# A change to a kernel

A Trainium2 kernel in Tile for eight cores. Each change is traced through the code before it is run; then its result is given, and at the end why.

## The inputs

From the reference program:

~~~python
kernel_name = 'mk_cond_resid_d4_seqx_r4_5e9815'
~~~

The reference program's inputs, by name, type and shape, before any split over the cores:

~~~text
x: bfloat16 [64, 64, 256]
cond_1024: bfloat16 [64, 256]
L0_cond_Wx: bfloat16 [256, 256]
L0_cond_Wh: bfloat16 [256, 256]
L0_cond_b: bfloat16 [256]
L1_cond_WQ_w: bfloat16 [256, 1024]
L1_cond_WQ_b: bfloat16 [1024]
L1_cond_WK_w: bfloat16 [256, 1024]
L1_cond_WK_b: bfloat16 [1024]
L1_cond_WV_w: bfloat16 [256, 1024]
L1_cond_WV_b: bfloat16 [1024]
L1_cond_WO_w: bfloat16 [1024, 256]
L1_cond_WO_b: bfloat16 [256]
L2_cond_Wx: bfloat16 [256, 1024]
L2_cond_Wh: bfloat16 [256, 1024]
L2_cond_b: bfloat16 [1024]
L3_cond_Wx: bfloat16 [256, 256]
L3_cond_Wh: bfloat16 [256, 256]
L3_cond_b: bfloat16 [256]
~~~

## The kernel

This version passes the check below. Parts that the changes do not touch are left out, as marked.

~~~python
import bisect
from concourse import mybir
from concourse.masks import make_identity
F = mybir.dt.float32
B = mybir.dt.bfloat16
AF = mybir.ActivationFunctionType
OP = mybir.AluOpType
AX = mybir.AxisListType
ET = mybir.EngineType
T = 64
NB = 8
ABLK = [(8 * i, 8 * i + 8) for i in range(8)]
OBLK = [(0, 16), (16, 32), (32, 48), (48, 56), (56, 60), (60, 62), (62, 63), (63, 64)]
S3 = [0, 4, 8, 16, 24, 32, 40, 48, 52, 56, 58, 60, 61, 62, 63, 64]
LAT = {("P", "A"): .178, ("P", "D"): .178, ("A", "P"): .175, ("A", "D"): .153, ("A", "A"): .2, ("A", "G"): .18,
       ("D", "P"): .15, ("D", "A"): .137, ("D", "D"): .132, ("D", "G"): .17, ("G", "P"): .2, ("G", "D"): .2,
       ("G", "A"): .2, ("G", "G"): .2, ("P", "P"): 0.0, ("P", "G"): .2}
class Plan:
    def __init__(self, nbank):
        self.busy = {e: [] for e in "PADG"}
        self.wr = {}
        self.rd = {}
        self.xb = {}
        self.banks = [[] for _ in range(nbank)]
        self.ops = []
        self.log = None
    def ready(self, key, t):
        self.wr[key] = (t, None)
    def when(self, eng, dur, r=(), w=(), x=None, after=0.0, pad=0.0):
        lat = lambda e: 0.0 if e is None else LAT[(e, eng)] + (pad if e != eng or eng in "AD" else 0.0)
        t = after
        for k in r:
            if k in self.wr:
                e, en = self.wr[k]
                t = max(t, e + lat(en))
        for k in w:
            if k in self.wr:
                e, en = self.wr[k]
                t = max(t, e + (lat(en) if en != eng else 0.0))
            for en, e in self.rd.get(k, {}).items():
                t = max(t, e + (lat(en) if en != eng else 0.0))
        return self.fit(eng, t, dur, x)
    def op(self, eng, dur, fn, r=(), w=(), x=None, after=0.0, pad=0.0):
        t = self.when(eng, dur, r, w, x, after, pad)
        e = t + dur
        iv = self.busy[eng]
        bisect.insort(iv, (t, e))
        undo = [(iv, (t, e))]
        if x:
            lst = self.xb.setdefault(x, [])
            ent = (t, e, eng)
            bisect.insort(lst, ent)
            undo.append((lst, ent))
        sav = []
        for k in r:
            d = self.rd.setdefault(k, {})
            sav.append((d, eng, d.get(eng)))
            d[eng] = max(d.get(eng, 0.0), e)
        sw = []
        for k in w:
            sw.append((k, self.wr.get(k), self.rd.get(k)))
            self.wr[k] = (e, eng)
            self.rd[k] = {}
        rec = (t, len(self.ops), fn)
        self.ops.append(rec)
        if self.log is not None:
            self.log.append((undo, sav, sw))
        return t, e
    def fit(self, eng, t, dur, x):
        iv = self.busy[eng]
        while True:
            i = max(bisect.bisect_right(iv, (t, 1e9)) - 1, 0)
            while i < len(iv):
                s, e = iv[i]
                if e <= t:
                    i += 1
                elif s >= t + dur:
                    break
                else:
                    t = e
                    i += 1
            if not x:
                return t
            bump = None
            for s, e, en in self.xb.get(x, ()):
                if en == eng:
                    continue
                if t < e + LAT[(en, eng)] and t + dur + LAT[(eng, en)] > s:
                    bump = max(bump or 0.0, e + LAT[(en, eng)])
            if bump is None:
                return t
            t = bump
# ... lines 93 to 127 left out
PEC = [.000834]
def tp(n, cols):
    return n * max(.0272, cols * PEC[0] + .0025)
def ta(n, psum=True):
    return (.053 if psum else .095) + n * .000833
def td(n, fast=False):
    return .07 + n * (.00053 if fast else .00105)
def tg(n):
    return .09 + n * .0022
def input_shard_spec():
    s = ("core_a", "core_b", "hbm")
    return {"x": (s, None, None), "cond_1024": (s, None)}
def kernel(tc, ins, outs):
# ... lines 141 to 143 left out
    P = Plan(4)
    PEC[0] = .000834
    def mm(o, l, r, start=False):
        return pe.matmul(o, l, r, start=start, stop=True, skip_group_check=True)
    with (
        tc.tile_pool(name="cst", bufs=1) as cst,
        tc.psum_pool(name="pp", bufs=1) as pp,
    ):
        def sb(name, shape, dt):
            return cst.tile(shape, dt, name=name)
        every = [sb(f"every{b}", [128, 8, 256], B) for b in range(len(OBLK))]
        with tc.collective(replica_groups=[list(range(8))], shared_outs=[e[0:(b - a) * NB] for e, (a, b) in zip(every, OBLK)],
                           sems=len(OBLK)) as cc:
            BA = pp.tile([128, 4, 16 * NB], F, name="BA")
            BB = pp.tile([128, 4, 16 * NB], F, name="BB")
            GFO = pp.tile([128, 4, 16 * NB], F, name="GFO")
            CT = pp.tile([128, 2, 64], F, name="CT")
            AT = [pp.tile([128, 512], F, name=f"at{i}") for i in range(4)]
            b0 = sb("b0", [2, 128], B)
# ... lines 163 to 166 left out
            xv = ins["x"].rearrange("n (b t) d -> b t n d", b=4)
            def bload(eng, dst, nm):
                eng.dma_start(out=dst, in_=ins[nm].rearrange("(c p) -> c p", p=128))
            def xload(b):
                sp.dma_start(out=xr[:, b, :], in_=xv[b])
            def wload(eng, name, k, m):
                w = sb("w_" + name, [128, k, m], B)
                eng.dma_start(out=w[:], in_=ins[name].rearrange("(k p) m -> p k m", p=128))
                return w
# ... lines 176 to 180 left out
            I = sb("I", [128, 128], B)
            E2 = sb("E2", [128, 32], B)
            Kb = sb("Kb", [128, 8, T + 2, NB], B)
# ... lines 184 to 186 left out
            maskf = sb("maskf", [128, 8], F)
            mt = sb("mt", [128, 16, 8], F)
            Sel = sb("Sel", [128, 24, 2, 64], B)
            avx = sb("avx", [128, 8 * 130], B)
            H0, H2, H3 = (sb(n, [128, 2, T, 6, NB], B) for n in ("H0", "H2", "H3"))
            zz = sb("zz", [128, 512], B)
            with tc.manual_schedule():
                dve.memset(zz[:], 0.0)
                dve.memset(warm[:], 0.0)
                for _ in range(7):
                    mm(GFO[:], zz[:, 0:128], zz[:], start=True)
                make_identity(nc, I[:])
                W0x = wload(act, "L0_cond_Wx", 2, 256)
                W0h = wload(act, "L0_cond_Wh", 2, 256)
                bload(act, brow[boff["L3_cond_b"]:boff["L3_cond_b"] + 2, :], "L3_cond_b")
                act.activation(warm[:], warm[:], AF.Sigmoid)
                xload(0)
# ... lines 204 to 208 left out
                WK = wload(sp, "L1_cond_WK_w", 2, 1024)
                WQ = wload(sp, "L1_cond_WQ_w", 2, 1024)
                WV = wload(sp, "L1_cond_WV_w", 2, 1024)
                WO = wload(sp, "L1_cond_WO_w", 8, 256)
# ... lines 213 to 237 left out
            xT = sb("xT", [128, 2, T, NB], B)
            b0T = sb("b0T", [128, 2], B)
            bT = sb("bT", [128, 36], B)
            bF = sb("bF", [128, 36], F)
            cT = sb("cT", [128, 2, NB], B)
            X1, X2, X3, X4 = (sb(n, [128, 2, T, NB], B) for n in ("X1", "X2", "X3", "X4"))
            akx = sb("akx", [128, 8, NB, 2], B)
            Y = sb("Y", [128, 256], B)
            def two(name, shape, dt):
                return [sb(f"{name}{i}", shape, dt) for i in range(2)]
            Q_ = two("Q", [128, 8, 128], B)
            prod_ = two("prod", [128, 3, 8, 128], B)
            V_ = two("V", [128, 3, 8, 128], B)
            att_ = two("att", [128, 8, 128], B)
            SS_ = two("SS", [128, 4, 16], F)
            sm_ = two("sm", [128, NB, 16], F)
            mx_ = two("mx", [128, 16], F)
            sd_ = two("sd", [128, 4, 16], F)
            e1_ = two("e1", [128, 4, 16], F)
            e2_ = two("e2", [128, 4, 16], F)
            su_ = two("su", [128, 16], F)
            pT_ = two("pT", [128, 128], B)
            pax_ = two("pax", [128, NB, 16], B)
            PA_ = two("PA", [128, 128], B)
            gf_ = two("gf", [128, 2, 8], F)
            go_ = two("go", [128, 2, 8], F)
            xo_ = [sb(f"xo{b}", [128, 256], B) for b in range(len(OBLK))]
            for k, t in [("x0", 2.7), ("c", 3.4), ("b0", 4.2), ("W0x", 3.4), ("W0h", 4.1), ("b", 5.4), ("WK", 7.4), ("WQ", 9.0),
                         ("WV", 10.5), ("WO", 12.1), ("x1", 12.3), ("W2x", 13.9), ("W2h", 15.5), ("x2", 15.7), ("x3", 15.9), ("W3x", 16.3),
                         ("W3h", 16.7), ("I", 1.9), ("Sel", 9.7), ("mt", 4.2), ("avx", 10.7)]:
                P.ready(k, t)
            def bcast(t, off, n, w):
                return t[:, off:off + n].unsqueeze(2).broadcast_to([128, n, w])
            def at_group(steps, pad=.05):
                def place(t):
                    fill, s, e, last = [], None, 0.0, {}
                    for eng, dur, fn, r, w in steps:
                        aft = t
                        for en, x in last.items():
                            aft = max(aft, x + (LAT[(en, eng[0])] + pad if en == "P" and eng != "P" else 0.0))
                        if len(eng) > 1:
                            ends = [P.when(g, d, r, w, None, aft, pad) + d for g, d in zip(eng, dur)]
                            i = 0 if ends[0] <= ends[1] + .1 else 1
                            eng, dur, fn = eng[i], dur[i], fn[i]
                        a, b = P.op(eng, dur, (lambda fn=fn, fill=fill: fn(AT[fill[0]])), r, w, after=aft, pad=pad)
                        last[eng] = b
                        s = a if s is None else min(s, a)
                        e = max(e, b)
                    return s - .02, e + .2, fill
                P.group(place)
            def keys(nm, ts, *rest):
                return [(nm, t) + rest for t in ts]
            def xtrans(b):
                def f1(bk):
                    for c in range(2):
                        mm(bk[:, c * 128:(c + 1) * 128], xr[:, b, c * 128:(c + 1) * 128], I[:], start=(c == 0))
                def f2(bk):
                    dve.tensor_copy(xT[:, :, b * 16:(b + 1) * 16, :], bk[:, 0:256].rearrange("p (c t n) -> p c t n", c=2, n=NB))
                at_group([("P", .14, f1, [f"x{b}", "I"], []), ("D", td(256), f2, [], keys("xT", range(b * 16, b * 16 + 16)))])
            def rows_T(src, k, dst, key, dkey, nch=1):
                def f1(bk):
                    for c in range(nch):
                        mm(bk[:, c * k:(c + 1) * k], src[:, c * 128:(c + 1) * 128], I[0:k, 0:k], start=(c == 0))
                def f2(bk):
                    dve.tensor_copy(dst, bk[:, 0:nch * k])
                at_group([("P", .06, f1, [key, "I"], []), ("D", td(nch * k), f2, [], [dkey])])
            rows_T(crow, 8, cT[:].rearrange("p c n -> p (c n)"), "c", "cT", 2)
            xtrans(0)
            rows_T(b0, 2, b0T[:], "b0", "b0T")
            def ring(Pt, c0, nch, size, t0, t1):
                s = (t0 % size) * NB
                return Pt[:, c0:c0 + nch, s:s + (t1 - t0) * NB]
            def rkeys(R, ts):
                return [(R[4], t % R[2]) for t in ts]
            def reseed(R, bt, off, bk, t0, t1):
                Pt, c0, size, nch, nm = R
                P.op("D", td(nch * 8 * (t1 - t0)),
                     lambda: dve.tensor_copy(ring(Pt, c0, nch, size, t0, t1), bcast(bt, off, nch, (t1 - t0) * NB)),
                     [bk], rkeys(R, range(t0, t1)), x=nm[0], pad=.03)
            def proj(R, W, wk_, col, X, xk, t0, t1, coff=0):
                Pt, c0, size, _, nm = R
                def f():
                    for m in range(2):
                        for k in range(2):
                            mm(ring(Pt, c0 + coff + m, 1, size, t0, t1), W[:, k, col + m * 128:col + (m + 1) * 128], X[:, k, t0:t1, :])
                P.op("P", tp(4, (t1 - t0) * 8), f, [wk_] + keys(xk, range(t0, t1)), rkeys(R, range(t0, t1)), x=nm[0], pad=.03)
            def rec(R, W, wk_, col, Hs, hk, t, coff=0, pad=0.0, wide=6):
                Pt, c0, size, _, nm = R
                def f():
                    for m in range(2):
                        c = c0 + coff + m
                        e = (c * size + t % size + 1) * NB
                        n = 1 if t == 0 else min(wide, e // NB)
                        o = Pt[:].rearrange("p c w -> p (c w)")[:, e - n * NB:e]
                        for k in range(2):
                            mm(o, W[:, k, col + m * 128:col + (m + 1) * 128],
                               cT[:, k, :] if t == 0 else Hs[:, k, t - 1, 6 - n:6, :])
                P.op("P", tp(4, 8 * wide), f, [wk_, "cT" if t == 0 else (hk, t - 1), (hk, "z", t // 8), (nm, t % size)], [(nm, t % size, coff)], x=nm[0], pad=pad)
            R0 = (BA, 0, 16, 2, ("BA", 0))
            R3 = (BB, 0, 16, 2, ("BB", 0))
            RF = (GFO, 0, 16, 4, ("GFO", 0))
            RI = (BA, 2, 16, 2, ("BA", 2))
            RG = (BB, 2, 16, 2, ("BB", 2))
            def seed(R, bt, off, bk, start):
                Pt, c0, size, n, nm = R
                s_, _ = P.op("P", tp(1, n * 128), lambda: mm(Pt[:, c0:c0 + n, :], I[:], bcast(bt, off, n, 128), start=start),
                     [bk, "I"] + ([] if start else [nm[0]]), rkeys(R, range(16)) + ([nm[0]] if start else []), x=nm[0])
                if Pt is GFO:
                    P.gfo = [s_]
            l0n = [0]
            def l0_until(t):
                while l0n[0] <= min(t, T - 1):
# ... lines 350 to 352 left out
                    if s % 8 == 0:
                        if s >= 16:
                            reseed(R0, b0T, 0, "b0T", s, s + 8)
                        proj(R0, W0x, "W0x", 0, xT, "xT", s, s + 8)
                    rec(R0, W0h, "W0h", 0, H0, "H0", s, wide=4 if s < 9 else 6)
                    P.op("A", ta(16), lambda s=s: act.activation(H0[:, :, s, 5, :], ring(BA, 0, 2, 16, s, s + 1), AF.Tanh),
                         [(("BA", 0), s % 16, 0)], [("H0", s), (("BA", 0), s % 16)], x="BA")
                    l0n[0] += 1
            def cond_proj(W, wk_, nm, readers):
                def f(bk):
                    mm(bk[:, 0:64], I[:], bcast(bT, boff[nm], 8, NB), start=True)
                    for c in range(8):
                        for k in range(2):
                            mm(bk[:, c * 8:c * 8 + 8], W[:, k, c * 128:(c + 1) * 128], cT[:, k, :])
                at_group([("P", tp(17, 8), f, [wk_, "bT", "cT", "I"], [])] + readers)
            def a_setup_k():
                cond_proj(WK, "WK", "L1_cond_WK_b", [
                    ("D", td(128), lambda bk: dve.tensor_tensor(
                        akx[:].rearrange("p c n g -> p (c n) g"), bk[:, 0:64].unsqueeze(2).broadcast_to([128, 64, 2]),
                        E2[:, 0:2].unsqueeze(1).broadcast_to([128, 64, 2]), OP.mult), [], ["akx"])])
            def a_setup_v():
                def cp(bk, g):
                    q = slice(g * 64, (g + 1) * 64)
                    dst = avx[q, :].rearrange("p (c x) -> p c x", x=130)[:, :, 0:128].rearrange("p c (n h) -> p c n h", h=16)[:, :, :, g]
                    act.activation(dst, bk[q, 0:64].rearrange("p (c n) -> p c n", n=NB), AF.Copy)
                cond_proj(WV, "WV", "L1_cond_WV_b", [
                    ("A", ta(64), lambda bk, g=g: cp(bk, g), [], ["avx"]) for g in range(2)])
                at_group([("P", tp(1, 256), lambda bk, c=c: mm(bk[:, 0:256], avx[:, c * 128:(c + 1) * 128], WO[:, c, :], start=(c == 0)),
                           ["avx", "WO"], []) for c in range(8)] + [
                          ("A", ta(256), lambda bk: act.activation(Y[:], bk[:, 0:256], AF.Copy), [], ["Y"])])
            def attn_block(b):
                t0, t1 = ABLK[b]
                nt = t1 - t0
                CB = nt * NB
                R = slice(0, CB)
# ... lines 388 to 391 left out
                cg = 32 // nt
                early = b < 2
                slack = -.2 if early else .6
                pb = nt <= 8
                Q, prod, V, att, p = Q_[z], prod_[z], V_[z], att_[z], pbuf[z]
                SS, sm, mx, sd, e1, e2, su = (q[z][R] for q in (SS_, sm_, mx_, sd_, e1_, e2_, su_))
                pT, pax, PA = pT_[z], pax_[z][R], PA_[z]
                mk = maskf[R].unsqueeze(2).broadcast_to([CB, NB, 16])
                def tn(ap):
                    return ap.rearrange("p c (t n) -> p c t n", n=NB)
                def vec(n, fast, f, r, w, pd=.04):
                    dD, dG = td(n, fast), tg(n)
                    eD = P.when("D", dD, r, w, None, 0.0, pd) + dD
                    eG = P.when("G", dG, r, w, None, 0.0, pd) + dG
                    if eG <= eD + slack:
                        P.op("G", dG, lambda: f(pool), r, w, pad=pd)
                    else:
                        P.op("D", dD, lambda: f(dve), r, w, pad=pd)
                vec(2 * kw, True, lambda e: e.tensor_tensor(X1[:, :, k0:k1, :], xT[:, :, k0:k1, :], H0[:, :, k0:k1, 5, :], OP.add),
                    keys("xT", range(k0, k1)) + keys("H0", range(k0, k1)), keys("X1", range(k0, k1)))
                for c0 in range(0, 8, cg):
                    cs = range(c0, c0 + cg)
                    sl = slice(c0, c0 + cg)
                    for isk in (True, False):
# ... lines 416 to 419 left out
                        if pb:
                            def f0(bk, bo=bo, wd=wd, c0=c0):
                                mm(bk[:, 0:cg * wd], I[:], bcast(bT, boff[bo] + c0, cg, wd), start=True)
                            steps = [("P", tp(1, cg * wd), f0, xk if b else xk[:3], [])]
                        else:
                            steps = []
                        for i, c in enumerate(cs):
                            def f1(bk, i=i, c=c, W=W, ta_=ta_, tb_=tb_, wd=wd):
                                for k in range(2):
                                    mm(bk[:, i * wd:(i + 1) * wd], W[:, k, c * 128:(c + 1) * 128], X1[:, k, ta_:tb_, :],
                                       start=(not pb and i == 0 and k == 0))
                            steps.append(("P", tp(2, wd), f1, xk, []))
                        if pb:
                            def f2(bk, isk=isk, ta_=ta_, tb_=tb_, wd=wd, sl=sl):
                                dst = Kb[:, sl, ta_ + 1:tb_ + 1, :] if isk else tn(Q[:, sl, R])
                                act.activation(dst, bk[:, 0:cg * wd].rearrange("p (c t n) -> p c t n", c=cg, n=NB), AF.Copy)
                            def f3(bk, isk=isk, ta_=ta_, tb_=tb_, wd=wd, sl=sl):
                                dst = Kb[:, sl, ta_ + 1:tb_ + 1, :] if isk else tn(Q[:, sl, R])
                                dve.tensor_copy(dst, bk[:, 0:cg * wd].rearrange("p (c t n) -> p c t n", c=cg, n=NB))
                            steps.append(("AD", (ta(cg * wd), td(cg * wd)), (f2, f3), [], sum(wks, [])))
                        else:
                            for i, c in enumerate(cs):
                                def f2(bk, i=i, c=c, isk=isk, ta_=ta_, tb_=tb_, wd=wd, bo=bo):
                                    dst = Kb[:, c, ta_ + 1:tb_ + 1, :] if isk else Q[:, c, R].rearrange("p (t n) -> p t n", n=NB)
                                    act.activation(dst, bk[:, i * wd:(i + 1) * wd].rearrange("p (t n) -> p t n", n=NB), AF.Identity,
                                                   bias=bF[:, boff[bo] + c:boff[bo] + c + 1])
                                def f3(bk, i=i, c=c, isk=isk, ta_=ta_, tb_=tb_, wd=wd, bo=bo):
                                    dst = Kb[:, c, ta_ + 1:tb_ + 1, :] if isk else Q[:, c, R].rearrange("p (t n) -> p t n", n=NB)
                                    dve.tensor_scalar(dst, bk[:, i * wd:(i + 1) * wd].rearrange("p (t n) -> p t n", n=NB),
                                                      bF[:, boff[bo] + c:boff[bo] + c + 1], None, OP.add)
                                steps.append(("AD", (ta(wd) + .095, td(wd)), (f2, f3), ["bF"], wks[i]))
                        at_group(steps)
                    for j in range(3):
                        vec(cg * CB, True, lambda e, j=j, sl=sl: e.tensor_tensor(
                            tn(prod[:, j, sl, R]), tn(Q[:, sl, R]), Kb[:, sl, t0 + j:t1 + j, :], OP.mult),
                            [("Q", z, c) for c in cs] + [("K", c, t) for c in cs for t in range(t0 + j - 1, t1 + j - 1)],
                            [("prod", z, j, c) for c in cs])
                if b == 0:
                    a_setup_k()
                def fs(bk, j, cs):
                    Sa = bk[R, 128:256].rearrange("p (n h) -> p n h", n=NB)
                    for c in cs:
                        if j == 3:
                            mm(Sa[:, :, 2 * c:2 * c + 2], Q[:, c, R], akx[:, c, :, :], start=(c == 0))
                        else:
                            mm(bk[R, 16 * j + 2 * c:16 * j + 2 * c + 32], prod[:, j, c, R], E2[:])
                allp = [("prod", z, j, c) for j in range(3) for c in range(8)]
                steps = [("P", tp(4, 8), lambda bk, j=j, c0=c0: fs(bk, j, range(c0, c0 + 4)),
                          ["akx"] + [("Q", z, c) for c in range(8)] + ([] if early else allp)
                          if j == 3 else [("prod", z, j, c) for c in range(c0, c0 + 4)], [])
                         for j in (3, 0, 1, 2) for c0 in (0, 4)]
                steps += [("D", td(128), lambda bk: dve.tensor_tensor(sm, bk[R, 128:256].rearrange("p (n h) -> p n h", n=NB), mk, OP.mult),
                           ["maskf"], [("sm", z)]),
                          ("A", ta(48), lambda bk: act.activation(SS[:, 0:3, :], bk[R, 0:48].rearrange("p (j h) -> p j h", j=3), AF.Copy),
                           [], [("SS", z)])]
                at_group(steps)
                def D(n, f, r, w):
                    P.op("D", td(n), f, [(k, z) for k in r], [(k, z) for k in w], pad=.03)
                D(128, lambda: dve.tensor_reduce(SS[:, 3, :], sm.rearrange("p n h -> p h n"), AX.X, OP.add), ["sm"], ["SS3"])
                D(64, lambda: dve.tensor_reduce(mx, SS.rearrange("p j h -> p h j"), AX.X, OP.max), ["SS", "SS3"], ["mx"])
                D(64, lambda: dve.tensor_tensor(sd, SS, mx.unsqueeze(1).broadcast_to([CB, 4, 16]), OP.subtract), ["SS", "SS3", "mx"], ["sd"])
                P.op("A", ta(64, False), lambda: act.activation(e2, sd, AF.Sigmoid, scale=-1.0), [("sd", z)], [("e2", z)], pad=.03)
                P.op("D", .48, lambda: dve.reciprocal(e1, e2), [("e2", z)], [("e1", z)], pad=.03)
                D(64, lambda: dve.tensor_reduce(su, e1.rearrange("p j h -> p h j"), AX.X, OP.add), ["e1"], ["su"])
                D(16, lambda: dve.tensor_scalar(su, su, -4.0, None, OP.add), ["su"], ["su"])
                P.op("D", .18, lambda: dve.reciprocal(su, su), [("su", z)], [("su", z)], pad=.03)
                D(64, lambda: dve.scalar_tensor_tensor(p[R, 0:64].rearrange("p (j h) -> p j h", j=4), e1, -1.0,
                                                       su.unsqueeze(1).broadcast_to([CB, 4, 16]), OP.add, OP.mult), ["e1", "su"], ["p"])
                at_group([("P", .04, lambda bk: mm(bk[0:128, R], p[R, :], I[R, R], start=True), [("p", z), "I"], []),
                          ("D", td(CB), lambda bk: dve.tensor_copy(pT[:, R], bk[0:128, R]), [], [("pT", z)])])
                for c0 in range(0, 8, cg):
                    cs = range(c0, c0 + cg)
                    sl = slice(c0, c0 + cg)
                    for j in range(3):
                        def f1(bk, j=j, cs=cs):
                            for i, c in enumerate(cs):
                                mm(bk[:, i * CB:(i + 1) * CB], Sel[:, j * 8 + c, :, :].rearrange("p g d -> p (g d)"), pT[:, R], start=(i == 0))
                        def f2(bk, j=j, sl=sl):
                            dve.tensor_tensor(tn(V[:, j, sl, R]), bk[:, 0:cg * CB].rearrange("p (c t n) -> p c t n", c=cg, n=NB),
                                              Kb[:, sl, t0 + j:t1 + j, :], OP.mult)
                        at_group([("P", tp(cg, CB), f1, ["Sel", ("pT", z)], []),
                                  ("D", td(cg * CB), f2, [("K", c, t) for c in cs for t in range(t0 + j - 1, t1 + j - 1)],
                                   [("V", z, j, c) for c in cs])])
                        if j == 0 or nt == 4:
                            continue
                        a, akey = (V[:, 0], ("V", z, 0)) if j == 1 else (att, ("att", z))
                        vec(cg * CB, True, lambda e, a=a, j=j, sl=sl: e.tensor_tensor(att[:, sl, R], a[:, sl, R], V[:, j, sl, R], OP.add),
                            [akey + (c,) for c in cs] + [("V", z, j, c) for c in cs], [("att", z, c) for c in cs])
                vec(128, False, lambda e: e.tensor_tensor(pax, p[R, 48:64].unsqueeze(1).broadcast_to([CB, NB, 16]), mk, OP.mult),
                    [("p", z), "maskf"], [("pax", z)])
# ... lines 510 to 513 left out
                def fo(bk, c):
                    for m in range(2):
                        mm(bk[:, m * CB:(m + 1) * CB], WO[:, c, m * 128:(m + 1) * 128], att[:, c, R], start=(c == 0 and m == 0))
                def fo2(bk):
                    for m in range(2):
                        mm(bk[:, m * CB:(m + 1) * CB], Y[:, m * 128:(m + 1) * 128], PA[:, R])
                if nt == 4:
                    def fov(bk, j, cs):
                        for c in cs:
                            for m in range(2):
                                mm(bk[:, m * CB:(m + 1) * CB], WO[:, c, m * 128:(m + 1) * 128], V[:, j, c, R], start=(j == 0 and c == 0 and m == 0))
                    steps = [("P", tp(8, CB), lambda bk, j=j, c0=c0: fov(bk, j, range(c0, c0 + 4)),
                              ["WO"] + [("V", z, j, c) for c in range(c0, c0 + 4)], []) for j in range(3) for c0 in (0, 4)]
# ... lines 527 to 531 left out
                    def fx(bk, m=m):
                        dve.scalar_tensor_tensor(X2[:, m, t0:t1, :], bk[:, m * CB:(m + 1) * CB].rearrange("p (t n) -> p t n", n=NB),
                                                 bF[:, boff["L1_cond_WO_b"] + m:boff["L1_cond_WO_b"] + m + 1], X1[:, m, t0:t1, :], OP.add, OP.add)
# ... lines 535 to 551 left out
            def un(ap):
                return ap.rearrange("p (c n) -> p c n", c=2)
            def l2_step(t):
# ... lines 555 to 557 left out
                c_old = CT[:, 1 - z, 0:32].rearrange("p (u s) -> p u s", s=2)
                tcn = CT[:, z, 32:48]
                def gate(R, col, coff, fn, w):
                    nm = R[4]
                    rec(R, W2h, "W2h", col, H2, "H2", t, coff=coff, wide=6 if t < 50 else 4)
                    P.op("A", ta(16), fn, [(nm, t % R[2], coff)], w + [(nm, t % R[2], "x", coff)], x=nm[0])
                    for k in ([(nm, t % R[2])] if not (R is RF and coff == 0) else []):
                        P.rd.setdefault(k, {})["A"] = max(P.rd.get(k, {}).get("A", 0.0), P.wr[(nm, t % R[2], "x", coff)][0])
                gate(RF, 256, 0, lambda: act.activation(gf[:], ring(GFO, 0, 2, 16, t, t + 1), AF.Sigmoid), [("gf", z)])
                if t > 0:
                    P.op("D", td(16), lambda: dve.tensor_tensor(E[:, :, 1], gf[:].rearrange("p c n -> p (c n)"), c_old[:, :, 1], OP.mult),
                         [("gf", z), ("c", 1 - z)], [("fc", z)])
                gate(RI, 0, 0, lambda: act.activation(un(D[:, :, 1]), ring(BA, 2, 2, 16, t, t + 1), AF.Sigmoid), [("gi", z)])
                gate(RG, 768, 0, lambda: act.activation(un(E[:, :, 0]), ring(BB, 2, 2, 16, t, t + 1), AF.Tanh), [("gg", z)])
                gate(RF, 512, 2, lambda: act.activation(go[:], ring(GFO, 2, 2, 16, t, t + 1), AF.Sigmoid), [("go", z)])
                aft = P.wr[("fc", z)][0] + .206 if t > 0 else 0.0
                P.op("D", .116, lambda: dve.tensor_tensor_scan(CT[:, z, 0:32], D[:].rearrange("p u s -> p (u s)"),
                                                             E[:].rearrange("p u s -> p (u s)"), 0.0, OP.mult, OP.add),
                     [("gi", z), ("gg", z), ("fc", z)], [("c", z)], after=aft)
                P.op("A", ta(16), lambda: act.activation(tcn, c_new[:, :, 1], AF.Tanh), [("c", z)], [("tc", z)])
                return P.op("D", td(16), lambda: dve.tensor_tensor(H2[:, :, t, 5, :], go[:], un(tcn), OP.mult),
                            [("go", z), ("tc", z)], [("H2", t)])[0]
            def l3_proj(t0, t1):
                late = t1 > 52
                n = 16 * (t1 - t0)
                P.op("D" if late else "G", td(n, True) if late else tg(n),
                     lambda: (dve if late else pool).tensor_tensor(X3[:, :, t0:t1, :], X2[:, :, t0:t1, :], H2[:, :, t0:t1, 5, :], OP.add),
                     keys("X2", range(t0, t1)) + keys("H2", range(t0, t1)), keys("X3", range(t0, t1)), pad=.03)
                if t0 >= 16:
                    reseed(R3, bT, boff["L3_cond_b"], "bT", t0, t1)
                proj(R3, W3x, "W3x", 0, X3, "X3", t0, t1)
            def l3_step(t):
                rec(R3, W3h, "W3h", 0, H3, "H3", t, pad=.03, wide=6 if t < 44 else 4)
                P.op("A", ta(16), lambda: act.activation(H3[:, :, t, 5, :], ring(BB, 0, 2, 16, t, t + 1), AF.Tanh),
                     [(("BB", 0), t % 16, 0)], [("H3", t), (("BB", 0), t % 16)], x="BB", pad=.03)
            def out_block(b):
# ... lines 594 to 598 left out
                P.op("D" if late else "G", td(2 * n, True) if late else tg(2 * n),
                     lambda: (dve if late else pool).tensor_tensor(X4[:, :, t0:t1, :], X3[:, :, t0:t1, :], H3[:, :, t0:t1, 5, :], OP.add),
                     keys("X3", ts) + keys("H3", ts), keys("X4", ts), pad=.03)
                def f1(bk):
                    for c in range(2):
                        mm(bk[0:n, c * 128:(c + 1) * 128], X4[:, c, t0:t1, :].rearrange("p t n -> p (t n)"), I[:], start=(c == 0))
                at_group([("P", .14, f1, keys("X4", ts) + ["I"], []),
                          ("D", td(256), lambda bk: dve.tensor_copy(xo[0:n], bk[0:n, 0:256]), [], [("xo", b)])], pad=.03)
                P.op("G", .3, lambda: cc.remote_dma_broadcast_einops(every[b][0:n], xo[0:n], remote_sem=cc.sems[b], repeat="R p f -> S p R f"),
                     [("xo", b)], [], pad=.05)
            def zeros(h, hk, a, b, eng):
                for u in range(a, b):
                    n = 8 * (u + 1)
                    P.op(eng, .7, lambda u=u, n=n: (dve if eng == "D" else pool).memset(h[:, :, 8 * u:n, 0:5, :], 0.0),
                         [], [(hk, "z", u)], after=10.7 if eng == "G" else 0.0)
            l0_until(ABLK[0][1])
            rows_T(brow, 36, bT[:], "b", "bT")
            P.op("D", td(36, True), lambda: dve.tensor_copy(bF[:], bT[:]), ["bT"], ["bF"])
# ... lines 617 to 619 left out
            P.op("D", .16, lambda: dve.tensor_reduce(maskf[:], mt[:].rearrange("p t n -> p n t"), AX.X, OP.max), ["mt"], ["maskf"])
# ... lines 621 to 623 left out
            for b, (t0, t1) in enumerate(ABLK):
# ... lines 625 to 642 left out
                while s3i < len(S3) - 1 and S3[s3i + 1] <= lim:
# ... lines 644 to 648 left out
                            ob += 1
                    s3i += 1
            hi = min(P.gfo)
            t = 4.3
            while True:
                t = P.fit("P", t, .24, None)
                if t + .24 > hi:
                    break
                P.op("P", .24, lambda: mm(GFO[:, 0:2, :], zz[:, 0:128], zz[:, 0:256], start=True), after=t)
                t += .3
            with tc.manual_schedule(engines={ET.PE, ET.Activation, ET.DVE, ET.Pool}):
                for _, _, fn in sorted(P.ops, key=lambda q: (q[0], q[1])):
                    fn()
            ov = out.rearrange("(r n) t d -> r t n d", n=NB)
            ot = out.rearrange("(r n) t d -> t n r d", n=NB)
            for b, (a, e) in enumerate(OBLK):
                R = slice(0, (e - a) * NB)
# ... lines 666 to 673 left out
~~~

## The check

Each version is built for the chip and then run in the instruction-level simulator with its race detector on. The run must end, and the outputs must be finite and agree with the reference within bounds. A version can fail by a data race, a semaphore race, a deadlock, NaN or inf, wrong values, a read of memory that it has not written, or a refusal by the build. The simulator fills memory that was never written with NaN and refuses most reads of bytes that still belong to an earlier tile. Tile gives a tile its slot at its first write; tiles of one tag take their slots in the order in which the code first writes them, while other ready work may be reordered; a deadlock over slots is found when the kernel is built.

## Change 1, to the kernel above

~~~diff
--- before.py
+++ after.py
@@ -40,12 +40,12 @@
             for en, e in self.rd.get(k, {}).items():
                 t = max(t, e + (lat(en) if en != eng else 0.0))
         return self.fit(eng, t, dur, x)
-    def op(self, eng, dur, fn, r=(), w=(), x=None, after=0.0, pad=0.0):
+    def op(self, eng, dur, fn, r=(), w=(), x=None, after=0.0, pad=0.0, guard=0.0):
         t = self.when(eng, dur, r, w, x, after, pad)
         e = t + dur
         iv = self.busy[eng]
-        bisect.insort(iv, (t, e))
-        undo = [(iv, (t, e))]
+        bisect.insort(iv, (t - guard, e))
+        undo = [(iv, (t - guard, e))]
         if x:
             lst = self.xb.setdefault(x, [])
             ent = (t, e, eng)
@@ -193,7 +193,7 @@
             with tc.manual_schedule():
                 dve.memset(zz[:], 0.0)
                 dve.memset(warm[:], 0.0)
-                for _ in range(7):
+                for _ in range(4):
                     mm(GFO[:], zz[:, 0:128], zz[:], start=True)
                 make_identity(nc, I[:])
                 W0x = wload(act, "L0_cond_Wx", 2, 256)
@@ -241,16 +241,14 @@
             bF = sb("bF", [128, 36], F)
             cT = sb("cT", [128, 2, NB], B)
             X1, X2, X3, X4 = (sb(n, [128, 2, T, NB], B) for n in ("X1", "X2", "X3", "X4"))
-            akx = sb("akx", [128, 8, NB, 2], B)
+            akT = sb("akT", [128, 8, NB], B)
             Y = sb("Y", [128, 256], B)
             def two(name, shape, dt):
                 return [sb(f"{name}{i}", shape, dt) for i in range(2)]
             Q_ = two("Q", [128, 8, 128], B)
-            prod_ = two("prod", [128, 3, 8, 128], B)
+            prod_ = two("prod", [128, 4, 8, 128], B)
             V_ = two("V", [128, 3, 8, 128], B)
             att_ = two("att", [128, 8, 128], B)
-            SS_ = two("SS", [128, 4, 16], F)
-            sm_ = two("sm", [128, NB, 16], F)
             mx_ = two("mx", [128, 16], F)
             sd_ = two("sd", [128, 4, 16], F)
             e1_ = two("e1", [128, 4, 16], F)
@@ -262,7 +260,7 @@
             gf_ = two("gf", [128, 2, 8], F)
             go_ = two("go", [128, 2, 8], F)
             xo_ = [sb(f"xo{b}", [128, 256], B) for b in range(len(OBLK))]
-            for k, t in [("x0", 2.7), ("c", 3.4), ("b0", 4.2), ("W0x", 3.4), ("W0h", 4.1), ("b", 5.4), ("WK", 7.4), ("WQ", 9.0),
+            for k, t in [("x0", 2.7), ("c", 3.4), ("b0", 4.2), ("W0x", 3.4), ("W0h", 4.1), ("b", 7.2), ("WK", 7.4), ("WQ", 9.0),
                          ("WV", 10.5), ("WO", 12.1), ("x1", 12.3), ("W2x", 13.9), ("W2h", 15.5), ("x2", 15.7), ("x3", 15.9), ("W3x", 16.3),
                          ("W3h", 16.7), ("I", 1.9), ("Sel", 9.7), ("mt", 4.2), ("avx", 10.7)]:
                 P.ready(k, t)
@@ -311,17 +309,18 @@
                 return [(R[4], t % R[2]) for t in ts]
             def reseed(R, bt, off, bk, t0, t1):
                 Pt, c0, size, nch, nm = R
-                P.op("D", td(nch * 8 * (t1 - t0)),
-                     lambda: dve.tensor_copy(ring(Pt, c0, nch, size, t0, t1), bcast(bt, off, nch, (t1 - t0) * NB)),
-                     [bk], rkeys(R, range(t0, t1)), x=nm[0], pad=.03)
+                for c in range(0, nch, 2):
+                    P.op("D", td(16 * (t1 - t0)),
+                         lambda c=c: dve.tensor_copy(ring(Pt, c0 + c, 2, size, t0, t1), bcast(bt, off + c, 2, (t1 - t0) * NB)),
+                         [bk], [(nm, t % size, "s", c) for t in range(t0, t1)] + rkeys(R, range(t0, t1)), x=nm[0], pad=.03)
             def proj(R, W, wk_, col, X, xk, t0, t1, coff=0):
                 Pt, c0, size, _, nm = R
-                def f():
-                    for m in range(2):
-                        for k in range(2):
-                            mm(ring(Pt, c0 + coff + m, 1, size, t0, t1), W[:, k, col + m * 128:col + (m + 1) * 128], X[:, k, t0:t1, :])
-                P.op("P", tp(4, (t1 - t0) * 8), f, [wk_] + keys(xk, range(t0, t1)), rkeys(R, range(t0, t1)), x=nm[0], pad=.03)
-            def rec(R, W, wk_, col, Hs, hk, t, coff=0, pad=0.0, wide=6):
+                def f(m):
+                    for k in range(2):
+                        mm(ring(Pt, c0 + coff + m, 1, size, t0, t1), W[:, k, col + m * 128:col + (m + 1) * 128], X[:, k, t0:t1, :])
+                for m in range(2):
+                    P.op("P", tp(2, (t1 - t0) * 8), lambda m=m: f(m), [wk_] + keys(xk, range(t0, t1)), rkeys(R, range(t0, t1)), x=nm[0], pad=.03)
+            def rec(R, W, wk_, col, Hs, hk, t, coff=0, pad=0.0, wide=6, guard=0.0):
                 Pt, c0, size, _, nm = R
                 def f():
                     for m in range(2):
@@ -332,7 +331,7 @@
                         for k in range(2):
                             mm(o, W[:, k, col + m * 128:col + (m + 1) * 128],
                                cT[:, k, :] if t == 0 else Hs[:, k, t - 1, 6 - n:6, :])
-                P.op("P", tp(4, 8 * wide), f, [wk_, "cT" if t == 0 else (hk, t - 1), (hk, "z", t // 8), (nm, t % size)], [(nm, t % size, coff)], x=nm[0], pad=pad)
+                P.op("P", tp(4, 8 * wide), f, [wk_, "cT" if t == 0 else (hk, t - 1), (hk, "z", t // 8), (nm, t % size)], [(nm, t % size, coff)], x=nm[0], pad=pad, guard=guard)
             R0 = (BA, 0, 16, 2, ("BA", 0))
             R3 = (BB, 0, 16, 2, ("BB", 0))
             RF = (GFO, 0, 16, 4, ("GFO", 0))
@@ -341,7 +340,8 @@
             def seed(R, bt, off, bk, start):
                 Pt, c0, size, n, nm = R
                 s_, _ = P.op("P", tp(1, n * 128), lambda: mm(Pt[:, c0:c0 + n, :], I[:], bcast(bt, off, n, 128), start=start),
-                     [bk, "I"] + ([] if start else [nm[0]]), rkeys(R, range(16)) + ([nm[0]] if start else []), x=nm[0])
+                     [bk, "I"] + ([] if start else [nm[0]]), rkeys(R, range(16)) + ([nm[0]] if start else []), x=nm[0],
+                             after=0.0 if R is R0 else 19.0)
                 if Pt is GFO:
                     P.gfo = [s_]
             l0n = [0]
@@ -359,17 +359,17 @@
                          [(("BA", 0), s % 16, 0)], [("H0", s), (("BA", 0), s % 16)], x="BA")
                     l0n[0] += 1
             def cond_proj(W, wk_, nm, readers):
-                def f(bk):
-                    mm(bk[:, 0:64], I[:], bcast(bT, boff[nm], 8, NB), start=True)
-                    for c in range(8):
+                def f(bk, c0):
+                    if c0 == 0:
+                        mm(bk[:, 0:64], I[:], bcast(bT, boff[nm], 8, NB), start=True)
+                    for c in range(c0, c0 + 2):
                         for k in range(2):
                             mm(bk[:, c * 8:c * 8 + 8], W[:, k, c * 128:(c + 1) * 128], cT[:, k, :])
-                at_group([("P", tp(17, 8), f, [wk_, "bT", "cT", "I"], [])] + readers)
+                at_group([("P", tp(4, 8) + (tp(1, 64) if c0 == 0 else 0), lambda bk, c0=c0: f(bk, c0), [wk_, "bT", "cT", "I"], [])
+                          for c0 in range(0, 8, 2)] + readers)
             def a_setup_k():
                 cond_proj(WK, "WK", "L1_cond_WK_b", [
-                    ("D", td(128), lambda bk: dve.tensor_tensor(
-                        akx[:].rearrange("p c n g -> p (c n) g"), bk[:, 0:64].unsqueeze(2).broadcast_to([128, 64, 2]),
-                        E2[:, 0:2].unsqueeze(1).broadcast_to([128, 64, 2]), OP.mult), [], ["akx"])])
+                    ("D", td(64), lambda bk: dve.tensor_copy(akT[:].rearrange("p c n -> p (c n)"), bk[:, 0:64]), [], ["akT"])])
             def a_setup_v():
                 def cp(bk, g):
                     q = slice(g * 64, (g + 1) * 64)
@@ -394,7 +394,7 @@
                 slack = -.2 if early else .6
                 pb = nt <= 8
                 Q, prod, V, att, p = Q_[z], prod_[z], V_[z], att_[z], pbuf[z]
-                SS, sm, mx, sd, e1, e2, su = (q[z][R] for q in (SS_, sm_, mx_, sd_, e1_, e2_, su_))
+                mx, sd, e1, e2, su = (q[z][R] for q in (mx_, sd_, e1_, e2_, su_))
                 pT, pax, PA = pT_[z], pax_[z][R], PA_[z]
                 mk = maskf[R].unsqueeze(2).broadcast_to([CB, NB, 16])
                 def tn(ap):
@@ -449,35 +449,28 @@
                                                       bF[:, boff[bo] + c:boff[bo] + c + 1], None, OP.add)
                                 steps.append(("AD", (ta(wd) + .095, td(wd)), (f2, f3), ["bF"], wks[i]))
                         at_group(steps)
-                    for j in range(3):
-                        vec(cg * CB, True, lambda e, j=j, sl=sl: e.tensor_tensor(
-                            tn(prod[:, j, sl, R]), tn(Q[:, sl, R]), Kb[:, sl, t0 + j:t1 + j, :], OP.mult),
-                            [("Q", z, c) for c in cs] + [("K", c, t) for c in cs for t in range(t0 + j - 1, t1 + j - 1)],
-                            [("prod", z, j, c) for c in cs])
-                if b == 0:
-                    a_setup_k()
+                    if b == 0 and c0 == 0:
+                        a_setup_k()
+                    for j in (3, 0, 1, 2):
+                        def fp(e, j=j, sl=sl):
+                            o = akT[:, sl, :].unsqueeze(2).broadcast_to([128, cg, nt, NB]) if j == 3 else Kb[:, sl, t0 + j:t1 + j, :]
+                            e.tensor_tensor(tn(prod[:, j, sl, R]), tn(Q[:, sl, R]), o, OP.mult)
+                        vec(cg * CB, True, fp, [("Q", z, c) for c in cs] + (["akT"] if j == 3 else [
+                            ("K", c, t) for c in cs for t in range(t0 + j - 1, t1 + j - 1)]), [("prod", z, j, c) for c in cs])
                 def fs(bk, j, cs):
-                    Sa = bk[R, 128:256].rearrange("p (n h) -> p n h", n=NB)
                     for c in cs:
-                        if j == 3:
-                            mm(Sa[:, :, 2 * c:2 * c + 2], Q[:, c, R], akx[:, c, :, :], start=(c == 0))
-                        else:
-                            mm(bk[R, 16 * j + 2 * c:16 * j + 2 * c + 32], prod[:, j, c, R], E2[:])
-                allp = [("prod", z, j, c) for j in range(3) for c in range(8)]
-                steps = [("P", tp(4, 8), lambda bk, j=j, c0=c0: fs(bk, j, range(c0, c0 + 4)),
-                          ["akx"] + [("Q", z, c) for c in range(8)] + ([] if early else allp)
-                          if j == 3 else [("prod", z, j, c) for c in range(c0, c0 + 4)], [])
+                        mm(bk[R, 16 * j + 2 * c:16 * j + 2 * c + 32], prod[:, j, c, R], E2[:], start=(j == 3 and c == 0))
+                allp = [("prod", z, j, c) for j in range(4) for c in range(8)]
+                steps = [("P", tp(4, 32), lambda bk, j=j, c0=c0: fs(bk, j, range(c0, c0 + 4)),
+                          ([] if early else allp) if j == 3 and c0 == 0 else [("prod", z, j, c) for c in range(c0, c0 + 4)], [])
                          for j in (3, 0, 1, 2) for c0 in (0, 4)]
-                steps += [("D", td(128), lambda bk: dve.tensor_tensor(sm, bk[R, 128:256].rearrange("p (n h) -> p n h", n=NB), mk, OP.mult),
-                           ["maskf"], [("sm", z)]),
-                          ("A", ta(48), lambda bk: act.activation(SS[:, 0:3, :], bk[R, 0:48].rearrange("p (j h) -> p j h", j=3), AF.Copy),
-                           [], [("SS", z)])]
+                S4 = lambda bk: bk[R, 0:64].rearrange("p (j h) -> p j h", j=4)
+                steps += [("D", td(64) + .06, lambda bk: dve.tensor_reduce(mx, S4(bk).rearrange("p j h -> p h j"), AX.X, OP.max), [], [("mx", z)]),
+                          ("D", td(64) + .06, lambda bk: dve.tensor_tensor(sd, S4(bk), mx.unsqueeze(1).broadcast_to([CB, 4, 16]), OP.subtract),
+                           [("mx", z)], [("sd", z)])]
                 at_group(steps)
                 def D(n, f, r, w):
                     P.op("D", td(n), f, [(k, z) for k in r], [(k, z) for k in w], pad=.03)
-                D(128, lambda: dve.tensor_reduce(SS[:, 3, :], sm.rearrange("p n h -> p h n"), AX.X, OP.add), ["sm"], ["SS3"])
-                D(64, lambda: dve.tensor_reduce(mx, SS.rearrange("p j h -> p h j"), AX.X, OP.max), ["SS", "SS3"], ["mx"])
-                D(64, lambda: dve.tensor_tensor(sd, SS, mx.unsqueeze(1).broadcast_to([CB, 4, 16]), OP.subtract), ["SS", "SS3", "mx"], ["sd"])
                 P.op("A", ta(64, False), lambda: act.activation(e2, sd, AF.Sigmoid, scale=-1.0), [("sd", z)], [("e2", z)], pad=.03)
                 P.op("D", .48, lambda: dve.reciprocal(e1, e2), [("e2", z)], [("e1", z)], pad=.03)
                 D(64, lambda: dve.tensor_reduce(su, e1.rearrange("p j h -> p h j"), AX.X, OP.add), ["e1"], ["su"])
@@ -500,7 +493,7 @@
                         at_group([("P", tp(cg, CB), f1, ["Sel", ("pT", z)], []),
                                   ("D", td(cg * CB), f2, [("K", c, t) for c in cs for t in range(t0 + j - 1, t1 + j - 1)],
                                    [("V", z, j, c) for c in cs])])
-                        if j == 0 or nt == 4:
+                        if j == 0 or b == 0:
                             continue
                         a, akey = (V[:, 0], ("V", z, 0)) if j == 1 else (att, ("att", z))
                         vec(cg * CB, True, lambda e, a=a, j=j, sl=sl: e.tensor_tensor(att[:, sl, R], a[:, sl, R], V[:, j, sl, R], OP.add),
@@ -517,7 +510,7 @@
                 def fo2(bk):
                     for m in range(2):
                         mm(bk[:, m * CB:(m + 1) * CB], Y[:, m * 128:(m + 1) * 128], PA[:, R])
-                if nt == 4:
+                if b == 0:
                     def fov(bk, j, cs):
                         for c in cs:
                             for m in range(2):
@@ -559,32 +552,32 @@
                 tcn = CT[:, z, 32:48]
                 def gate(R, col, coff, fn, w):
                     nm = R[4]
-                    rec(R, W2h, "W2h", col, H2, "H2", t, coff=coff, wide=6 if t < 50 else 4)
-                    P.op("A", ta(16), fn, [(nm, t % R[2], coff)], w + [(nm, t % R[2], "x", coff)], x=nm[0])
+                    rec(R, W2h, "W2h", col, H2, "H2", t, coff=coff, wide=6 if t < 50 else 4, guard=.1 if R is RF and coff == 0 else 0.0)
+                    P.op("A", ta(16), fn, [(nm, t % R[2], coff)], w + [(nm, t % R[2], "x", coff)], x=nm[0], guard=.05)
                     for k in ([(nm, t % R[2])] if not (R is RF and coff == 0) else []):
                         P.rd.setdefault(k, {})["A"] = max(P.rd.get(k, {}).get("A", 0.0), P.wr[(nm, t % R[2], "x", coff)][0])
                 gate(RF, 256, 0, lambda: act.activation(gf[:], ring(GFO, 0, 2, 16, t, t + 1), AF.Sigmoid), [("gf", z)])
                 if t > 0:
                     P.op("D", td(16), lambda: dve.tensor_tensor(E[:, :, 1], gf[:].rearrange("p c n -> p (c n)"), c_old[:, :, 1], OP.mult),
-                         [("gf", z), ("c", 1 - z)], [("fc", z)])
+                         [("gf", z), ("c", 1 - z)], [("fc", z)], guard=.08)
                 gate(RI, 0, 0, lambda: act.activation(un(D[:, :, 1]), ring(BA, 2, 2, 16, t, t + 1), AF.Sigmoid), [("gi", z)])
                 gate(RG, 768, 0, lambda: act.activation(un(E[:, :, 0]), ring(BB, 2, 2, 16, t, t + 1), AF.Tanh), [("gg", z)])
                 gate(RF, 512, 2, lambda: act.activation(go[:], ring(GFO, 2, 2, 16, t, t + 1), AF.Sigmoid), [("go", z)])
                 aft = P.wr[("fc", z)][0] + .206 if t > 0 else 0.0
                 P.op("D", .116, lambda: dve.tensor_tensor_scan(CT[:, z, 0:32], D[:].rearrange("p u s -> p (u s)"),
                                                              E[:].rearrange("p u s -> p (u s)"), 0.0, OP.mult, OP.add),
-                     [("gi", z), ("gg", z), ("fc", z)], [("c", z)], after=aft)
-                P.op("A", ta(16), lambda: act.activation(tcn, c_new[:, :, 1], AF.Tanh), [("c", z)], [("tc", z)])
+                     [("gi", z), ("gg", z), ("fc", z)], [("c", z)], after=aft, guard=.06)
+                P.op("A", ta(16), lambda: act.activation(tcn, c_new[:, :, 1], AF.Tanh), [("c", z)], [("tc", z)], guard=.06)
                 return P.op("D", td(16), lambda: dve.tensor_tensor(H2[:, :, t, 5, :], go[:], un(tcn), OP.mult),
-                            [("go", z), ("tc", z)], [("H2", t)])[0]
+                            [("go", z), ("tc", z)], [("H2", t)], guard=.08)[0]
             def l3_proj(t0, t1):
                 late = t1 > 52
                 n = 16 * (t1 - t0)
                 P.op("D" if late else "G", td(n, True) if late else tg(n),
                      lambda: (dve if late else pool).tensor_tensor(X3[:, :, t0:t1, :], X2[:, :, t0:t1, :], H2[:, :, t0:t1, 5, :], OP.add),
                      keys("X2", range(t0, t1)) + keys("H2", range(t0, t1)), keys("X3", range(t0, t1)), pad=.03)
-                if t0 >= 16:
-                    reseed(R3, bT, boff["L3_cond_b"], "bT", t0, t1)
+                if t0 >= 16 and t0 % 8 == 0:
+                    reseed(R3, bT, boff["L3_cond_b"], "bT", t0, t0 + 8)
                 proj(R3, W3x, "W3x", 0, X3, "X3", t0, t1)
             def l3_step(t):
                 rec(R3, W3h, "W3h", 0, H3, "H3", t, pad=.03, wide=6 if t < 44 else 4)
@@ -602,10 +595,13 @@
                 def f1(bk):
                     for c in range(2):
                         mm(bk[0:n, c * 128:(c + 1) * 128], X4[:, c, t0:t1, :].rearrange("p t n -> p (t n)"), I[:], start=(c == 0))
-                at_group([("P", .14, f1, keys("X4", ts) + ["I"], []),
-                          ("D", td(256), lambda bk: dve.tensor_copy(xo[0:n], bk[0:n, 0:256]), [], [("xo", b)])], pad=.03)
+                cps = [("D", td(256), lambda bk: dve.tensor_copy(xo[0:n], bk[0:n, 0:256]), [], [("xo", b)])]
+                if late:
+                    cps = [("D", td(128), lambda bk: dve.tensor_copy(xo[0:n, 0:128], bk[0:n, 0:128]), [], [("xo", b)]),
+                           ("A", ta(128), lambda bk: act.activation(xo[0:n, 128:256], bk[0:n, 128:256], AF.Copy), [], [("xo2", b)])]
+                at_group([("P", .14, f1, keys("X4", ts) + ["I"], [])] + cps, pad=.03)
                 P.op("G", .3, lambda: cc.remote_dma_broadcast_einops(every[b][0:n], xo[0:n], remote_sem=cc.sems[b], repeat="R p f -> S p R f"),
-                     [("xo", b)], [], pad=.05)
+                     [("xo", b), ("xo2", b)], [], pad=.05)
             def zeros(h, hk, a, b, eng):
                 for u in range(a, b):
                     n = 8 * (u + 1)
@@ -649,13 +645,13 @@
                             ob += 1
                     s3i += 1
             hi = min(P.gfo)
-            t = 4.3
+            t = 2.4
             while True:
-                t = P.fit("P", t, .24, None)
-                if t + .24 > hi:
+                t = P.fit("P", t, .13, None)
+                if t + .13 > hi:
                     break
-                P.op("P", .24, lambda: mm(GFO[:, 0:2, :], zz[:, 0:128], zz[:, 0:256], start=True), after=t)
-                t += .3
+                P.op("P", .11, lambda: mm(GFO[:, 0, :], zz[:, 0:128], zz[:, 0:128], start=True), after=t)
+                t += .11
             with tc.manual_schedule(engines={ET.PE, ET.Activation, ET.DVE, ET.Pool}):
                 for _, _, fn in sorted(P.ops, key=lambda q: (q[0], q[1])):
                     fn()
~~~

### Trace

1. Hunks, in order.
- `Plan.op` gains `guard`, which widens the entry in `busy[eng]`.
- The first GFO warm-up loop goes from 7 trips to 4.
- `akx` becomes `akT` [128,8,8]; `prod_` gets a fourth j; `SS_` and `sm_` go; `b` is ready at 7.2.
- `reseed` is cut into two-chunk copies, and `proj` is cut per m.
- `rec` passes `guard`; `seed` gets `after=19.0` except for R0.
- `cond_proj` is cut into four PE steps; `a_setup_k` becomes a copy.
- The `j == 3` score is now a product on DVE or Pool plus E2 matmuls; max and subtract read PSUM.
- `nt == 4` becomes `b == 0`.
- `l2_step` gets guards; the l3 reseed covers 8 steps; the late output copy is split over DVE and ScalarE.
- The GFO filler is narrower and starts at 2.4.

2. Guard. `bisect.insort(iv, (t - guard, e))` and the undo entry hold the same tuple. Can a widened entry hide another in `fit`? With (6.95,7.0) present, an op at 7.0 with guard .1 stores (6.9,7.1), sorted first. A query at 6.96 starts its scan at (6.95,7.0) and can return 7.0, an overlap. Emission uses `sorted(P.ops, key=lambda q: (q[0], q[1]))` with the unwidened t. A reader still gets t no earlier than its writer's end, and ties go by index. The overlap spoils only the time estimate.

3. Warm-up and filler. GFO is written with `start=True` by fillers ending before `hi = min(P.gfo)`. The RF seed starts at 19.0 or later and is `s_`. `t + .13 > hi` breaks the loop before an op of .11 could pass it. All are PE writes, so they land in order. zz is memset in the first phase. The fillers' GFO bytes are seeded over before any gate reads them.

4. Seeds. For RI, RG, R3 and RF, `after=19.0` only moves the time. `rkeys(R, range(16))` is still written, so a later `proj` or `rec` waits. With `start=False` the `nm[0]` read stays. The seed calls are left out; the R0 exemption keeps the first layer as it was.

5. reseed and proj. For RF with nch 4 the copies take c=0 and c=2, at `off + c`, columns c0+c..c0+c+1. Both write the same rkeys on DVE; the second waits for the first's end, so `wr` holds the later. The following `proj` is ordered behind it. The two halves of `proj` write disjoint chunks. All carry `x=nm[0]`.

6. l3 reseed. S3 starts 16, 24, 32, 40, 48, 56 satisfy `t0 % 8 == 0`. The reseed at 48 fills slots 0..7 for 48..55, so 52 needs none; the one at 56 fills slots 8..15 for 56..63, covering 58, 60, 61, 62, 63. Slots 8..15 last belonged to 40..47, whose activations write `(("BB", 0), s)`, a key the reseed writes too. Wide `rec` writes into neighbour slots add zero, which leaves a fresh seed alone. The order of `l3_step` calls is left out.

7. cond_proj. The bias matmul with `start=True` over columns 0..63 is in the c0=0 step. Steps c0=2,4,6 follow, since `last["P"]` bounds each. `akT` gets all 64 columns from one DVE copy. `a_setup_k()` runs at b=0, c0=0, before the first `fp`, so "akT" is in `wr` when j=3 is planned.

8. The new product. cg=32//8=4; `akT[:, sl, :].unsqueeze(2).broadcast_to([128, 4, 8, 8])` matches `tn(Q)`. It is SBUF in and out, legal on Pool and DVE. The n index equals the row's own n, which the mask used to select, so the value is the same up to a bf16 rounding.

9. Score columns. j=3, c=0 starts the bank and writes 48..79; c=7 ends at 93. j=0 writes 0..45, bits clear at first, then adds; j=1 reaches 61, j=2 reaches 77. Extra E2 columns are zeros as in the earlier code, so overlaps add zero. By the Trainium skill's PSUM page a clear bit overwrites and a set bit adds; only one start is issued. Columns 0..63 hold four sets of 16 heads.

10. Does the first score step wait for its operand? The reads are `([] if early else allp) if j == 3 and c0 == 0 else [...]`. For b=0 and b=1, `early` is true and the list is empty. The matmuls over `prod[:, 3, 0:4, R]` thus have no planned wait on the product. Were they emitted before the product's write, they would read unwritten bytes, as nothing else orders them. Only bank and PE availability hold them back.

11. Follow that by times for b=0. H0 through step 8 puts X1 near 10. The four K/Q groups then take PE about .45 each for products: roughly 9.95 to 11.75. Seeds hold their banks from 7.5 to 9 on, so four groups can occupy all four banks. The first comes free near 11.1, while PE is packed to about 11.75. Q for c0=0 is evacuated near 11.35, and j=3 is the first product, starting near 11.5. The score step would fall near 11.75, after it. The margin is small and rests on `group`, which is left out; its bank choice is not guessed. For b=1 the same pattern recurs if banks are reused.

12. Softmax input. `tensor_reduce` and `tensor_tensor` each have one PSUM input, with mx in SBUF; legal. ("mx", z) orders them, and the bank is held to the second's end. No use of SS or sm remains in the printed lines; `mk` is still used by pax.

13. b==0 path. `fov` with CB=64 writes columns 0..127, start at j=0, c=0, m=0. V keys are read, and `att` is skipped under the same test. Lines 527 to 531 are left out.

14. Late output. DVE reads columns 0..127 and ScalarE 128..255 of one bank. `last` places ScalarE after DVE ends, and same-bank accesses by two engines are serialised anyway. The broadcast reads both ("xo", b) and ("xo2", b).

15. Space: prod_ adds 4096 bytes per partition; SS_, sm_ and akx give back about 1660. Growth is small.

16. Weighing. The only open place is step 10: an unplanned read for b=0 and b=1, which would appear as a read of unwritten memory. Step 11 suggests that bank and PE occupancy place it after the write, though narrowly. All else closes. The forecast is a pass with that read as the riskiest access; the line behind it is `for j in (3, 0, 1, 2)`, which makes its product first.

Verdict before the run: it passes the check (chance of passing: 57 in 100).

### Result

The version read memory that it had not written, or went out of bounds.

~~~text
concourse.bass_interp.WorkerFailure: Worker process crashed during simulation: 1 (exit code 1), 2 (exit code 1), 3 (exit code 1), 4 (exit code 1), 5 (exit code 1), 6 (exit code 1), 7 (exit code 1), 8 (exit code 1)
Worker 1 raised RuntimeError: Attempt to read data for sbuf tensor prod1_221 (id: 60) accessed memory that's uninitialized
(The other workers' errors are in this exception's `raised`, and on stderr.)
~~~

## Trying a fix

Step 10 found this fault; the message reports uninitialized bytes in prod1_221, the prod_[z] tile likely used by b=1, where early leaves the first score step's list empty. The repair must give that step its own four j=3 keys, which its matmuls read.

~~~diff
--- before.py
+++ after.py
@@ -463,5 +463,5 @@
                 allp = [("prod", z, j, c) for j in range(4) for c in range(8)]
                 steps = [("P", tp(4, 32), lambda bk, j=j, c0=c0: fs(bk, j, range(c0, c0 + 4)),
-                          ([] if early else allp) if j == 3 and c0 == 0 else [("prod", z, j, c) for c in range(c0, c0 + 4)], [])
+                          allp if not early and j == 3 and c0 == 0 else [("prod", z, j, c) for c in range(c0, c0 + 4)], [])
                          for j in (3, 0, 1, 2) for c0 in (0, 4)]
                 S4 = lambda bk: bk[R, 0:64].rearrange("p (j h) -> p j h", j=4)
~~~

For b=0 and b=1 the first score step now reads the keys of j=3, c=0..3, so its planned start cannot precede the end of the product's write, and the emission sort keeps that order. The later blocks keep allp, which contains those keys. No tile or bank is added; only plan times shift. The remaining risk is a second fault that the crash hid, perhaps in reseeding or in the left-out lines. Chance of passing: 86 in 100.

The patched version passed the check.

The run confirms that naming the four product keys is enough for b=0 and b=1; the patched version was not run on a chip. The patch cures the fault by ordering the step behind what it reads. It gives up only starts ahead of the product, keeps all the rest of the change, and leaves `allp` for later blocks. The step with c0 = 4 already named its keys. Tying prod1 to b=1 leans on left-out lines, as the word "likely" before the patch admits.

## Why change 1 failed

The planner places an op by the keys it names, through `when`, and emits by `sorted(P.ops, key=lambda q: (q[0], q[1]))`; a read emitted before its write has nothing to wait for. Before the change the early `j == 3` step named "akx" and every Q key, its real operands, so leaving out `allp` was harmless. A chip would be harmed too: by the code's order the matmul would consume whatever SBUF held, and the scores would be wrong (not run).

The trace in hindsight. Step 10 reached the cause and said that early emission would read unwritten bytes. Step 11 then set it aside with estimated times for b=0 and, for b=1, one sentence: "the same pattern recurs if banks are reused". An estimated gap is not an order in this planner: `when` starts from `after` and rises only through named keys, and for a step without `x`, as here, `fit` only looks for room on the engine from there on. The step did say that its margin was small and rested on the left-out `group`.

Step 16 rested the pass on `for j in (3, 0, 1, 2)`, "which makes its product first". That is the order of the planning calls, while emission sorts by planned time and uses call order only for ties.

Step 2 is too strong: "A reader still gets t no earlier than its writer's end" holds for a named key, the writer's or one whose op is itself planned behind the write, or for a writer that is an earlier step of the same group, and the step of this fault had neither.

To carry over. When a change gives a planned step a new operand that a planned op outside the step's group writes, check that the step's read list names, in every branch, that operand's key or a key whose op is itself planned behind the operand's write; in a planner that emits by planned time, estimated times and call order do not replace the key.
